# A change to a kernel

A Trainium2 kernel in Tile for eight cores. Each change is traced through the code before it is run; then its result is given, and at the end why.

## The inputs

From the reference program:

~~~python
kernel_name = 'mk_seq_postln_d1_jaxref_r4_80aa3b'
~~~

The reference program's inputs, by name, type and shape, before any split over the cores:

~~~text
L0_attn_x: bfloat16 [8, 512, 256]
L0_attn_ln1_w: bfloat16 [256]
L0_attn_ln1_b: bfloat16 [256]
L0_attn_Wqk: bfloat16 [64, 256]
L0_attn_bqk: bfloat16 [64]
L0_attn_Wv: bfloat16 [512, 256]
L0_attn_bv: bfloat16 [512]
L0_attn_Wg: bfloat16 [512, 256]
L0_attn_bg: bfloat16 [512]
L0_attn_Wo: bfloat16 [256, 512]
L0_attn_bo: bfloat16 [256]
L0_attn_ln2_w: bfloat16 [256]
L0_attn_ln2_b: bfloat16 [256]
L0_attn_gamma: bfloat16 [4, 64]
L0_attn_beta: bfloat16 [4, 64]
L0_attn_pos_emb: bfloat16 [65]
L0_ffn_Wfc_s: bfloat16 [256, 1024]
L0_ffn_bfc_s: bfloat16 [1024]
L0_ffn_Wproj_s: bfloat16 [1024, 256]
L0_ffn_bproj_s: bfloat16 [256]
L0_ffn_Wr: bfloat16 [256, 8]
L0_ffn_Wfc: bfloat16 [8, 256, 1024]
L0_ffn_bfc: bfloat16 [8, 1024]
L0_ffn_Wproj: bfloat16 [8, 1024, 256]
L0_ffn_bproj: bfloat16 [8, 256]
~~~

## The kernel

This version passes the check below.

~~~python
import contextlib
import numpy as np
import ml_dtypes
import concourse.bass as bass
from concourse import mybir
AF = mybir.ActivationFunctionType
OP = mybir.AluOpType
BF = mybir.dt.bfloat16
F32 = mybir.dt.float32
F16 = mybir.dt.float16
U32 = mybir.dt.uint32
I32 = mybir.dt.int32
E = mybir.EngineType
def input_shard_spec():
    return {"L0_attn_x": (("core_a", "core_b", "hbm"), None, None)}
def _consts():
    P = 128
    r = np.arange(P)
    ident = np.eye(P, dtype=np.float32)
    swap = np.where(r < 64, r, 64 + (r - 64 + 32) % 64)
    perm = np.zeros((P, P), np.float32)
    perm[swap, r] = 1.0
    ff = (r[:, None] % 64 == r[None, :] % 64).astype(np.float32)
    flip = np.zeros((P, P), np.float32)
    flip[r, (r // 64) * 64 + 63 - r % 64] = 1.0
    ones = np.ones((P, P), np.float32)
    ut = (r[:, None] < r[None, :]).astype(np.float32)
    half = 32
    pos = np.arange(512, dtype=np.float32)
    inv = (np.float32(10000.0) ** (-np.arange(half, dtype=np.float32) / np.float32(half))).astype(np.float32)
    sinu = pos[:, None] * inv[None, :]
    sin, cos = np.sin(sinu).T, np.cos(sinu).T
    cs = np.concatenate([cos, cos, -sin, sin], 0)
    a = np.concatenate([ident, perm], 1).astype(ml_dtypes.bfloat16)
    cen = np.eye(256, dtype=np.float32) - np.float32(1 / 256)
    cen = np.concatenate([cen[:P], cen[P:]], 1)
    b = np.concatenate([ff, flip, cs, ones, ut, cen], 1).astype(ml_dtypes.bfloat16)
    iota2 = np.broadcast_to(np.arange(1024)[None], (P, 1024))
    iotat = np.broadcast_to(np.arange(512)[None], (P, 512))
    aux = np.zeros((P, 4, 4))
    aux[:, :, 0] = r[:, None] + 128 * np.arange(4)[None]
    h = np.concatenate([iota2, iotat, aux.reshape(P, 16)], 1).astype(np.float16)
    iota8 = np.broadcast_to(np.arange(8)[None], (P, 8))
    slotid = r[:, None] + 128 * np.arange(8)[None]
    f = np.concatenate([iota8, slotid], 1).astype(np.float32)
    return a, b, h, f
def kernel(tc, ins, outs):
    nc = tc.nc
    out = outs[0]
    I = {k.replace("L0_attn_", "").replace("L0_ffn_", "f_"): v for k, v in ins.items()}
    cd = [nc.inline_tensor(v, name=f"k_consts{i}") for i, v in enumerate(_consts())]
    rdram = nc.dram_tensor("k_rel", [1, 128], BF)
    V, S, G, T = nc.vector, nc.scalar, nc.gpsimd, nc.tensor
    def row2(ap):
        return ap.rearrange("(r c) -> r c", c=128)
    with (
        tc.sbuf_pool(name="w", bufs=1) as wp,
        tc.sbuf_pool(name="sb", bufs=2) as sb,
        tc.psum_pool(name="ps", bufs=1) as ps,
        contextlib.ExitStack() as es,
    ):
        def W(shape, dt, name):
            return wp.tile(shape, dt, name=name)
        def mm(shape=(128, 512), dt=F32):
            return ps.tile(list(shape), dt, name="mm", tag="mm", bufs=4)
        def tp(shape=(128, 1024), dt=BF):
            return ps.tile(list(shape), dt, name="tp", tag="tp", bufs=2)
        es.enter_context(tc.manual_schedule())
        vecA = W([32, 128], BF, "vecA")
        V.memset(vecA[:], 0.0)
        wu = W([128, 512], BF, "wu")
        V.memset(wu[:], 0.0)
        brow = W([1, 1024], BF, "brow")
        neghalf = W([128, 4], F32, "neghalf")
        G.memset(neghalf[:], -0.5)
        q, q2 = nc.sync, nc.scalar
        x = W([128, 4, 256], BF, "x")
        ca = W([128, 256], BF, "ca")
        pe = W([1, 65], BF, "pe")
        wqk = W([128, 256], BF, "wqk")
        wv = W([128, 4, 256], BF, "wv")
        wg = W([128, 4, 256], BF, "wg")
        wo = W([128, 2, 512], BF, "wo")
        w2 = W([128, 256], BF, "w2")
        cb = W([128, 1536], BF, "cb")
        xs = I["x"][0].rearrange("(c p) d -> p c d", p=128)
        q.dma_start(out=x[:, 0:2, :], in_=xs[:, 0:2, :])
        q2.dma_start(out=ca[:], in_=cd[0][:, :])
        q.dma_start(out=x[:, 2:4, :], in_=xs[:, 2:4, :])
        q.dma_start(out=wqk[:], in_=bass.AP(tensor=I["Wqk"], offset=0, ap=[[0, 2], [256, 64], [1, 256]]))
        q2.dma_start(out=vecA[9:11], in_=row2(I["ln1_w"]))
        q2.dma_start(out=vecA[11:13], in_=row2(I["ln1_b"]))
        q2.dma_start(out=vecA[0:1, 0:64], in_=I["bqk"][None, :])
        q.dma_start(out=vecA[1:5, 0:64], in_=I["gamma"][:, :])
        q.dma_start(out=vecA[5:9, 0:64], in_=I["beta"][:, :])
        q.dma_start(out=wv[:], in_=I["Wv"].rearrange("(c p) d -> p c d", p=128))
        q.dma_start(out=vecA[13:17], in_=row2(I["bg"]))
        q.dma_start(out=vecA[17:19], in_=row2(I["bo"]))
        S.preload_act_table_set("silu_and_others")
        ident, perm = ca[:, 0:128], ca[:, 128:256]
        q.dma_start(out=wg[:], in_=I["Wg"].rearrange("(c p) d -> p c d", p=128))
        q.dma_start(out=cb[:], in_=cd[1][:, :])
        q.dma_start(out=pe[:], in_=I["pos_emb"][None, :])
        q.dma_start(out=w2[:], in_=I["ln2_w"][None, :].to_broadcast([128, 256]))
        q.dma_start(out=brow[0:1, 0:512], in_=I["bv"][None, :])
        q.dma_start(out=wo[:], in_=I["Wo"].rearrange("(c p) d -> p c d", p=128))
        ff, flip, cs = cb[:, 0:128], cb[:, 128:256], cb[:, 256:768]
        ones, ut, cen = cb[:, 768:896], cb[:, 896:1024], cb[:, 1024:1536].rearrange("p (k d) -> p k d", k=2)
        b2 = W([128, 256], BF, "b2")
        q.dma_start(out=b2[:], in_=I["ln2_b"][None, :].to_broadcast([128, 256]))
        rel = W([1, 128], BF, "rel")
        G.tensor_copy(rel[:], pe[:, 32:33].to_broadcast([1, 128]))
        G.tensor_copy(rel[:, 63:96], pe[:, 0:33])
        G.tensor_copy(rel[:, 31:63], pe[:, 32:0:-1])
        q.dma_start(out=rdram[0:1, 0:128], in_=rel[:, 0:128])
        vecB = W([88, 128], BF, "vecB")
        q.dma_start(out=vecB[64:72], in_=row2(I["f_bfc_s"]))
        q.dma_start(out=vecB[0:64], in_=I["f_bfc"].rearrange("e (r c) -> (e r) c", c=128))
        q.dma_start(out=vecB[72:88], in_=I["f_bproj"].rearrange("e (r c) -> (e r) c", c=128))
        hank = W([128, 64], BF, "hank")
        q.dma_start(out=hank[:], in_=bass.AP(tensor=rdram, offset=0, ap=[[0, 2], [1, 64], [1, 64]]))
        q.dma_start(out=brow[0:1, 768:1024], in_=I["f_bproj_s"][None, :])
        wr = W([128, 2, 8], BF, "wr")
        q.dma_start(out=wr[:], in_=I["f_Wr"].rearrange("(c p) e -> p c e", p=128))
        ch = W([128, 1552], F16, "ch")
        cf = W([128, 16], F32, "cf")
        iota, iotat, aux = ch[:, 0:1024], ch[:, 1024:1536], ch[:, 1536:1552].rearrange("p (c a) -> p c a", c=4)
        iota8, slotid = cf[:, 0:8], cf[:, 8:16]
        wfc, wpj = [], []
        srcs = [(I["f_Wfc_s"], I["f_Wproj_s"])] + [(I["f_Wfc"][e], I["f_Wproj"][e]) for e in range(8)]
        for e in range(9):
            a = W([128, 2, 1024], BF, f"wfc{e}")
            q.dma_start(out=a[:], in_=srcs[e][0].rearrange("(c p) h -> p c h", p=128))
            if e == 0:
                q.dma_start(out=cf[:], in_=cd[3][:, :])
                q.dma_start(out=ch[:], in_=cd[2][:, :])
            b = W([128, 8, 256], BF, f"wpj{e}")
            q.dma_start(out=b[:], in_=srcs[e][1].rearrange("(c p) h -> p c h", p=128))
            wfc.append(a)
            wpj.append(b)
        big = W([128, 8, 1024], BF, "big")
        vg = W([128, 8, 512], BF, "vg")
        xga = W([128, 2, 1536], BF, "xga")
        yTa = W([128, 2, 1536], BF, "yTa")
        yte = [W([128, 2, 512], BF, f"yte{i}") for i in range(3)]
        def bn(c, src, st, mv):
            V.bn_stats(st[:, c, :], src)
            V.bn_aggr(mv[:, c, :], st[:, c, :])
        def rstd(mv, cs_):
            n = cs_.stop - cs_.start
            ve = sb.tile([128, n], F32, name="ve", bufs=4)
            V.tensor_scalar(ve[:], mv[:, cs_, 1], 1e-5, None, OP.add)
            rs = sb.tile([128, n], F32, name="rs", bufs=8)
            G.tensor_tensor(rs[:], ve[:], neghalf[:, 0:n], OP.pow)
            return rs
        def transp(dst, blocks, idn, eng):
            t = tp()
            for n, b in enumerate(blocks):
                T.transpose(t[:, 128 * n : 128 * n + 128], b, ident if idn is None else idn)
            eng(dst, t[:, : 128 * len(blocks)])
        def flat(t):
            return t[:].rearrange("p a b -> p (a b)")
        def warm(n, after=None):
            p = tp((128, 512), F32)
            if after is not None:
                T.matmul(p[0:2, 0:2], after, after, start=True, stop=True)
            for _ in range(n):
                T.matmul(p[:], wu[:, 0:128], wu[:], start=True, stop=True)
        warm(10)
        st = W([128, 4, 6], F32, "st1")
        mv = W([128, 4, 2], F32, "mv1")
        xn = W([128, 4, 256], BF, "xn")
        rss = []
        for h in range(2):
            for c in (2 * h, 2 * h + 1):
                bn(c, x[:, c, :], st, mv)
            rss.append(rstd(mv, slice(2 * h, 2 * h + 2)))
        wqkT = W([128, 2, 128], BF, "wqkT")
        transp(flat(wqkT), [wqk[:, 128 * k : 128 * k + 128] for k in range(2)], perm, S.copy)
        wvT = W([128, 2, 512], BF, "wvT")
        transp(flat(wvT), [wv[:, j, 128 * k : 128 * k + 128] for k in range(2) for j in range(4)], None, S.copy)
        for c in range(4):
            V.tensor_scalar(xn[:, c, :], x[:, c, :], mv[:, c, 0:1], rss[c // 2][:, c % 2 : c % 2 + 1], OP.subtract, OP.mult)
            if c == 1:
                V.tensor_copy(vecA[0:9, 64:96], vecA[0:9, 32:64])
                V.tensor_copy(vecA[0:9, 96:128], vecA[0:9, 0:32])
        cA = W([128, 32], F32, "cA")
        xT = W([128, 2, 512], BF, "xT")
        t = tp()
        T.transpose(t[:, 0:32], vecA[:], ident[0:32, 0:32])
        V.tensor_copy(cA[:], t[:, 0:32])
        for k in range(2):
            t = tp((128, 512))
            for c in range(4):
                T.transpose(t[:, 128 * c : 128 * c + 128], xn[:, c, 128 * k : 128 * k + 128], ident)
            if k == 0:
                V.tensor_scalar(xT[:, k, :], t[:], cA[:, 9 + k : 10 + k], cA[:, 11 + k : 12 + k], OP.mult, OP.add)
            else:
                S.activation(xT[:, k, :], t[:], AF.Identity, scale=cA[:, 9 + k : 10 + k], bias=cA[:, 11 + k : 12 + k])
        im = W([128, 2, 512], BF, "im")
        G.tensor_copy(im[:, :, 0:256], cen)
        G.tensor_tensor(im[:, :, 256:512], cen, w2[:, None, :].to_broadcast([128, 2, 256]), OP.mult)
        bob = W([128, 2], BF, "bob")
        G.tensor_copy(bob[:], cA[:, 17:19])
        u_ps = mm()
        for k in range(2):
            T.matmul(u_ps[:], wqkT[:, k, :], xT[:, k, :], start=k == 0, stop=k == 1)
        u = W([128, 512], BF, "u")
        S.activation(u[:], u_ps[:], AF.Silu, bias=cA[:, 0:1])
        TT = {}
        def head(h):
            tt = W([128, 512], BF, f"T{h}")
            V.tensor_scalar(tt[:], u[:], cA[:, 1 + h : 2 + h], cA[:, 5 + h : 6 + h], OP.mult, OP.add)
            V.tensor_tensor(tt[:], tt[:], cs, OP.mult)
            TT[h] = tt
        v = vg[:, 0:4, :]
        gT = vg[:, 4:8, :]
        def val(c):
            p = mm()
            for k in range(2):
                T.matmul(p[:], xT[:, k, 128 * c : 128 * c + 128], wvT[:, k, :], start=k == 0, stop=False)
            T.matmul(p[:], ones[0:1, :], brow[:, 0:512], start=False, stop=True)
            S.activation(v[:, c, :], p[:], AF.Silu)
        wgT = W([128, 2, 512], BF, "wgT")
        def gate(j):
            p = mm()
            for k in range(2):
                T.matmul(p[:], wgT[:, k, 128 * j : 128 * j + 128], xT[:, k, :], start=k == 0, stop=k == 1)
            S.activation(gT[:, j, :], p[:], AF.Silu, bias=cA[:, 13 + j : 14 + j])
        transp(flat(wgT), [wg[:, j, 128 * k : 128 * k + 128] for k in range(2) for j in range(4)], None, V.tensor_copy)
        head(2)
        val(0)
        val(1)
        head(0)
        kf = W([128, 512], BF, "kf")
        kfp = mm()
        T.matmul(kfp[:], ff, TT[2][:], start=True, stop=True)
        val(2)
        S.copy(kf[:], kfp[:])
        head(3)
        val(3)
        bias = W([128, 128], F32, "bias")
        V.memset(bias[:], -1e30)
        bp = tp((128, 64), F32)
        T.matmul(bp[:], flip, hank[:], start=True, stop=True)
        V.tensor_copy(bias[0:64, 0:64], bp[0:64])
        V.tensor_copy(bias[64:128, 64:128], bp[64:128])
        p = mm()
        for c in range(4):
            s_ = slice(128 * c, 128 * c + 128)
            T.matmul(p[:, s_], kf[:, s_], TT[0][:, s_], start=True, stop=True)
        z = W([128, 4, 128], F32, "z")
        V.scalar_tensor_tensor(z[:], p[:].rearrange("p (a b) -> p a b", a=4), 1.0 / 64, bias[:, None, :].to_broadcast([128, 4, 128]), OP.mult, OP.add)
        at = W([128, 4, 128], BF, "at")
        V.scalar_tensor_tensor(at[:], z[:], 0.0, z[:], OP.max, OP.mult)
        lk = W([128, 4, 128], BF, "lk")
        p = mm()
        for c in range(4):
            s_ = slice(128 * c, 128 * c + 128)
            T.matmul(p[:, s_], TT[3][:, s_], ff, start=True, stop=True)
        S.copy(flat(lk), p[:])
        gate(0)
        kvp = mm()
        for c in range(4):
            T.matmul(kvp[:], lk[:, c, :], v[:, c, :], start=c == 0, stop=c == 3)
        kv = W([128, 512], BF, "kv")
        S.mul(kv[:], kvp[:], 1.0 / 512)
        head(1)
        woT = W([128, 4, 512], BF, "woT")
        def wot(j):
            p = tp((128, 512), F32)
            for k in range(2):
                T.matmul(p[:], wo[:, k, 128 * j : 128 * j + 128], im[:, k, :], start=k == 0, stop=k == 1)
            S.copy(woT[:, j, :], p[:])
        for j in range(1, 4):
            gate(j)
        wot(0)
        wot(1)
        S.preload_act_table_set("gelu_apprx_tanh_and_others")
        gd = W([128, 4, 512], BF, "gd")
        for j in range(4):
            p = mm()
            T.matmul(p[:], kv[:, 128 * j : 128 * j + 128], TT[1][:], start=True, stop=False)
            for c in range(4):
                T.matmul(p[:, 128 * c : 128 * c + 128], v[:, c, 128 * j : 128 * j + 128], at[:, c, :], start=False, stop=c == 3)
            V.tensor_tensor(gd[:, j, :], p[:], gT[:, j, :], OP.mult)
            if j < 2:
                wot(2 + j)
        p = tp((1, 512), F32)
        for k in range(2):
            T.matmul(p[:], bob[:, k : k + 1], im[:, k, :], start=k == 0, stop=k == 1)
        brow2 = W([1, 512], BF, "brow2")
        S.copy(brow2[:], p[:])
        cB = W([128, 88], F32, "cB")
        t = tp()
        T.transpose(t[:, 0:88], vecB[:], ident[0:88, 0:88])
        S.copy(cB[:], t[:, 0:88])
        xb = W([128, 4, 256], F32, "xb")
        G.tensor_tensor(xb[:], x[:], b2[:, None, :].to_broadcast([128, 4, 256]), OP.add)
        x2 = wv
        x2T = wvT
        y1 = W([128, 4, 256], F32, "y1")
        sq = W([128, 256], F32, "sq")
        st2, mv2 = W([128, 4, 6], F32, "st2"), W([128, 4, 2], F32, "mv2")
        st3, mv3 = W([128, 4, 6], F32, "st3"), W([128, 4, 2], F32, "mv3")
        rsq, rs3, aos = [None] * 2, [None] * 2, [None] * 4
        def outproj(c):
            ao = aos[c] = mm()
            for j in range(4):
                T.matmul(ao[:], gd[:, j, 128 * c : 128 * c + 128], woT[:, j, :], start=j == 0, stop=False)
            T.matmul(ao[:], ones[0:1, :], brow2[:], start=False, stop=True)
            if c % 2:
                S.activation(sq[:], ao[:, 0:256], AF.Square, scale=1.0 / 16, accum_out=mv2[:, c, 1:2])
            else:
                bn(c, ao[:, 0:256], st2, mv2)
        def resid(c):
            V.scalar_tensor_tensor(y1[:, c, :], aos[c][:, 256:512], rsq[c // 2][:, c % 2 : c % 2 + 1], xb[:, c, :], OP.mult, OP.add)
        def norm(c):
            V.tensor_scalar(x2[:, c, :], y1[:, c, :], mv3[:, c, 0:1], rs3[c // 2][:, c % 2 : c % 2 + 1], OP.subtract, OP.mult)
        def x2t(h):
            t = tp((128, 2, 256))
            for i in range(2):
                for k in range(2):
                    T.transpose(t[:, k, 128 * i : 128 * i + 128], x2[:, 2 * h + i, 128 * k : 128 * k + 128], ident)
            S.copy(x2T[:, :, 256 * h : 256 * h + 256], t[:])
        outproj(0)
        outproj(1)
        rsq[0] = rstd(mv2, slice(0, 2))
        outproj(2)
        outproj(3)
        resid(0)
        resid(1)
        rsq[1] = rstd(mv2, slice(2, 4))
        warm(6)
        bn(0, y1[:, 0, :], st3, mv3)
        bn(1, y1[:, 1, :], st3, mv3)
        rs3[0] = rstd(mv3, slice(0, 2))
        resid(2)
        resid(3)
        warm(4, rsq[1][:])
        bn(2, y1[:, 2, :], st3, mv3)
        norm(0)
        norm(1)
        warm(3, rs3[0][:])
        x2t(0)
        bn(3, y1[:, 3, :], st3, mv3)
        rs3[1] = rstd(mv3, slice(2, 4))
        norm(2)
        norm(3)
        warm(4)
        x2t(1)
        lg = tp((128, 4, 8), F32)
        for c in range(4):
            for k in range(2):
                T.matmul(lg[:, c, :], x2T[:, k, 128 * c : 128 * c + 128], wr[:, k, :], start=k == 0, stop=k == 1)
        hs = big[:, 0:4, :].rearrange("p a (b f) -> p (a b) f", f=512)
        def shared_fc(j):
            p = mm()
            for k in range(2):
                T.matmul(p[:], wfc[0][:, k, 128 * j : 128 * j + 128], x2T[:, k, :], start=k == 0, stop=k == 1)
            S.activation(hs[:, j, :], p[:], AF.Gelu_apprx_tanh, bias=cB[:, 64 + j : 65 + j])
        for j in range(5):
            shared_fc(j)
        mx = W([128, 4, 8], F32, "mx")
        mi = W([128, 4, 8], U32, "mi")
        for c in range(4):
            V.max(mx[:, c, :], lg[:, c, :])
        for c in range(4):
            V.max_index(mi[:, c, :], mx[:, c, :], lg[:, c, :])
        ef = W([128, 4, 2], F32, "ef")
        V.tensor_copy(ef[:], mi[:, :, 0:2])
        i8 = iota8[:, None, None, :].to_broadcast([128, 4, 2, 8])
        eb = ef[:, :, :, None].to_broadcast([128, 4, 2, 8])
        mk = W([128, 2, 4, 2, 8], BF, "mk")
        V.tensor_tensor(mk[:, 0], i8, eb, OP.is_equal)
        V.tensor_tensor(mk[:, 1], i8, eb, OP.is_gt)
        sel = W([128, 2, 4, 8], BF, "sel")
        mkf = mk[:].rearrange("p t c i e -> p (t c) i e")
        V.tensor_tensor(sel[:].rearrange("p t c e -> p (t c) e"), mkf[:, :, 0, :], mkf[:, :, 1, :], OP.add)
        d = W([128, 4], F32, "d")
        V.tensor_tensor(d[:], mx[:, :, 0], mx[:, :, 1], OP.subtract)
        th = W([128, 4], F32, "th")
        S.activation(th[:], d[:], AF.Tanh, scale=0.5)
        rk = tp((128, 6, 8), F32)
        for c in range(4):
            for c2 in range(4):
                T.matmul(rk[:, c, :], ones, sel[:, 1, c2, :], start=c2 == 0, stop=False)
            for c2 in range(c):
                T.matmul(rk[:, c, :], ones, sel[:, 0, c2, :], start=False, stop=False)
            T.matmul(rk[:, c, :], ut, sel[:, 0, c, :], start=False, stop=True)
        for c in range(4):
            T.matmul(rk[:, 4:6, :], ones, sel[:, :, c, :], start=c == 0, stop=c == 3)
        tmp = W([128, 4, 2, 8], F32, "tmp")
        V.tensor_tensor(tmp[:], mk[:, 0], rk[:, 0:4, None, :].to_broadcast([128, 4, 2, 8]), OP.mult)
        sl = W([128, 4, 2], F32, "sl")
        V.tensor_reduce(sl[:], tmp[:], axis=mybir.AxisListType.X, op=OP.add)
        ssum, sdif = W([128, 4], F32, "ssum"), W([128, 4], F32, "sdif")
        V.tensor_tensor(ssum[:], sl[:, :, 0], sl[:, :, 1], OP.add)
        G.tensor_copy(aux[:, :, 1], sl[:, :, 0])
        G.tensor_copy(aux[:, :, 2], th[:])
        G.tensor_scalar(aux[:, :, 3], th[:], -0.5, 0.5, OP.mult, OP.add)
        Pm = big[:, 4:8, :].bitcast(F16)
        pa = [sb.tile([128, 1024], F16, name="pa", bufs=3) for _ in range(3)]
        shared_fc(5)
        shared_fc(6)
        shared_fc(7)
        for c in (2, 3):
            S.activation(pa[c - 1][:], iota, AF.Abs, bias=ssum[:, c : c + 1], scale=-2.0)
        for c in range(2):
            V.tensor_scalar(pa[0][:], iota, sl[:, c, 0:1], None, OP.is_equal)
            V.tensor_scalar(Pm[:, c, :], iota, sl[:, c, 1:2], None, OP.is_equal)
            V.tensor_tensor(Pm[:, c, :], Pm[:, c, :], pa[0][:], OP.add)
            if c == 0:
                V.tensor_tensor(sdif[:], sl[:, :, 0], sl[:, :, 1], OP.subtract)
                V.scalar_tensor_tensor(sdif[:], sdif[:], -1.0, sdif[:], OP.mult, OP.max)
                cnt = W([1, 16], I32, "cnt")
                V.tensor_scalar(cnt[:, 0:8], rk[0:1, 4, :], 1.0, None, OP.max)
                V.tensor_copy(cnt[:, 8:16], rk[0:1, 5, :])
        for c in (2, 3):
            V.tensor_scalar(Pm[:, c, :], pa[c - 1][:], sdif[:, c : c + 1], None, OP.is_equal)
        G.memset(xga[:, :, 1024:1536], 0.0)
        for t in yte:
            G.memset(t[:], 0.0)
        acc = ps.tile([128, 4, 256], F32, name="acc", bufs=1)
        for h in range(2):
            T.matmul(acc[:, 2 * h : 2 * h + 2, :], ones[0:1, :], brow[:, None, 768:1024].to_broadcast([1, 2, 256]), start=True, stop=False, skip_group_check=True)
        def shared_proj(c):
            for k in range(2):
                yield T.matmul(acc[:, c, 128 * k : 128 * k + 128], x2T[:, k, 128 * c : 128 * c + 128], ident, start=False, stop=False, skip_group_check=True)
            for j in range(8):
                yield T.matmul(acc[:, c, :], hs[:, j, 128 * c : 128 * c + 128], wpj[0][:, j, :], start=False, stop=False, skip_group_check=True)
        for c in range(2):
            for _ in shared_proj(c):
                pass
        filler = (m for c in (2, 3) for m in shared_proj(c))
        gp = [[mm() for k in range(2)] for s in range(2)]
        for c in range(4):
            for s in range(2):
                for k in range(2):
                    T.matmul(gp[s][k][:], x2[:, c, 128 * k : 128 * k + 128], Pm[:, c, 512 * s : 512 * s + 512], start=c == 0, stop=c == 3)
        for s in range(2):
            for k in range(2):
                (S.copy if k else V.tensor_copy)(xga[:, k, 512 * s : 512 * s + 512], gp[s][k][:])
        ax_ps = tp((128, 8, 4), F32)
        for b in range(8):
            for c in range(4):
                T.matmul(ax_ps[:, b, :], Pm[:, c, 128 * b : 128 * b + 128], aux[:, c, :], start=c == 0, stop=c == 3)
        ax = W([128, 8, 4], F32, "ax")
        why = "counts of at most 512 tokens, clamped to at least 1 on the device"
        vals = []
        for h in range(2):
            _, vv = nc.values_load_multi_w_load_instructions(cnt[0:1, 4 * h : 4 * h + 4], engines=(E.PE, E.Activation, E.DVE), min_val=1, max_val=512, skip_runtime_bounds_check_because=why)
            vals += list(vv)
        why = "sums of the counts of at most 1024 pairs"
        offs = []
        for h in range(2):
            _, vv = nc.values_load_multi_w_load_instructions(cnt[0:1, 8 + 4 * h : 12 + 4 * h], engines=(E.DVE,), min_val=0, max_val=1024, skip_runtime_bounds_check_because=why)
            offs += list(vv)
        for e in range(8):
            for eng in (T, S, V):
                eng.move_shape([eng.shape_register(e)], [[(1, vals[e])]])
        tc.no_sync_barrier()
        xge, hTs, pp = [None] * 8, [None] * 8, [None] * 8
        def fetch(e):
            if e == 0:
                xge[e] = xga
                return
            t = sb.tile([128, 2, 512], BF, name="xge", bufs=3)
            V.tensor_copy(t[:], xga[:, :, bass.ds(offs[e], 512)])
            xge[e] = t
        def fc(e, j):
            pr, ar = T.shape_register(e), S.shape_register(e)
            if j == 0:
                hTs[e] = sb.tile([128, 8, 512], BF, name="hT")
            p = mm()
            for k in range(2):
                T.matmul(p[:].shape_from_register(pr), wfc[1 + e][:, k, 128 * j : 128 * j + 128], xge[e][:, k, 0:512].shape_from_register(pr), start=k == 0, stop=k == 1)
            S.activation(hTs[e][:, j, :].shape_from_register(ar), p[:].shape_from_register(ar), AF.Gelu_apprx_tanh, bias=cB[:, 8 * e + j : 8 * e + j + 1])
        def proj(e, j):
            pr = T.shape_register(e)
            if j == 0:
                pp[e] = [tp((128, 512), F32) for k in range(2)]
            for k in range(2):
                T.matmul(pp[e][k][:].shape_from_register(pr), wpj[1 + e][:, j, 128 * k : 128 * k + 128], hTs[e][:, j, :].shape_from_register(pr), start=j == 0, stop=j == 7)
        def collect(e):
            dr = V.shape_register(e)
            dst = yTa if e == 0 else yte[e % 3]
            for k in range(2):
                V.tensor_scalar(dst[:, k, 0:512].shape_from_register(dr), pp[e][k][:].shape_from_register(dr), cB[:, 72 + 2 * e + k : 73 + 2 * e + k], None, OP.add)
            if e > 0:
                V.tensor_copy(yTa[:, :, bass.ds(offs[e], 512)], dst[:])
        fetch(0)
        fetch(1)
        V.tensor_copy(ax[:], ax_ps[:])
        gt = W([128, 8], F32, "gt")
        V.tensor_tensor(gt[:], ax[:, :, 1], slotid, OP.is_equal)
        V.tensor_tensor(gt[:], gt[:], ax[:, :, 2], OP.mult)
        V.tensor_tensor(gt[:], gt[:], ax[:, :, 3], OP.add)
        Gm = vg
        fetch(2)
        for j in range(8):
            fc(0, j)
            for _ in range(2):
                next(filler, None)
        for e in range(8):
            for j in range(8):
                if e < 7:
                    fc(e + 1, j)
                proj(e, j)
                if e == 0:
                    next(filler, None)
            if e + 3 < 8:
                fetch(e + 3)
            G.tensor_scalar(Gm[:, e, :], iotat, ax[:, e, 0:1], gt[:, e : e + 1], OP.is_equal, OP.mult)
            collect(e)
        y = gd[:].rearrange("p a (b d) -> p (a b) d", d=256)
        for b in range(4):
            t = mm((128, 512), BF)
            for i in range(2):
                for k in range(2):
                    s_ = 256 * b + 128 * i
                    T.transpose(t[:, 256 * i + 128 * k : 256 * i + 128 * k + 128], yTa[:, k, s_ : s_ + 128], ident)
            (S.copy if b % 2 else V.tensor_copy)(y[:, 2 * b : 2 * b + 2, :].rearrange("p a b -> p (a b)"), t[:])
        mine = wg
        st4, mv4 = W([128, 4, 6], F32, "st4"), W([128, 4, 2], F32, "mv4")
        for h in range(2):
            for c in (2 * h, 2 * h + 1):
                for b in range(8):
                    T.matmul(acc[:, c, :], Gm[:, b, 128 * c : 128 * c + 128], y[:, b, :], start=False, stop=b == 7, skip_group_check=True)
            for c in (2 * h, 2 * h + 1):
                bn(c, acc[:, c, :], st4, mv4)
            rs = rstd(mv4, slice(2 * h, 2 * h + 2))
            for i in range(2):
                c = 2 * h + i
                V.tensor_scalar(mine[:, c, :], acc[:, c, :], mv4[:, c, 0:1], rs[:, i : i + 1], OP.subtract, OP.mult)
        es.close()
        every = big
        with tc.collective(replica_groups=[list(range(8))], shared_outs=[every[:]], sems=1) as cc:
            (recv,) = cc.sems
            cc.remote_dma_broadcast_einops(every[:], mine[:].rearrange("p a b -> p (a b)"), remote_sem=recv, repeat="R p f -> S p R f")
            cc.wait_inc(recv, 16, acquire=[every[:]])
        for r in range(8):
            (nc.sync if r % 2 else nc.scalar).dma_start(out=out[r].rearrange("(c p) d -> p c d", p=128), in_=every[:, r, :].rearrange("p (c d) -> p c d", c=4))
~~~

## The check

Each version is built for the chip and then run in the instruction-level simulator with its race detector on. The run must end, and the outputs must be finite and agree with the reference within bounds. A version can fail by a data race, a semaphore race, a deadlock, NaN or inf, wrong values, a read of memory that it has not written, or a refusal by the build. The simulator fills memory that was never written with NaN and refuses most reads of bytes that still belong to an earlier tile. Tile gives a tile its slot at its first write; tiles of one tag take their slots in the order in which the code first writes them, while other ready work may be reordered; a deadlock over slots is found when the kernel is built.

## Change 1, to the kernel above

~~~diff
--- before.py
+++ after.py
@@ -31,10 +31,13 @@
     sinu = pos[:, None] * inv[None, :]
     sin, cos = np.sin(sinu).T, np.cos(sinu).T
     cs = np.concatenate([cos, cos, -sin, sin], 0)
-    a = np.concatenate([ident, perm], 1).astype(ml_dtypes.bfloat16)
+    one0 = np.zeros((P, P), np.float32)
+    one0[0] = 1.0
     cen = np.eye(256, dtype=np.float32) - np.float32(1 / 256)
     cen = np.concatenate([cen[:P], cen[P:]], 1)
-    b = np.concatenate([ff, flip, cs, ones, ut, cen], 1).astype(ml_dtypes.bfloat16)
+    a = np.concatenate([ident, perm], 1).astype(ml_dtypes.bfloat16)
+    cen = cen.astype(ml_dtypes.bfloat16)
+    b = np.concatenate([ff, flip, cs, ones, ut, one0], 1).astype(ml_dtypes.bfloat16)
     iota2 = np.broadcast_to(np.arange(1024)[None], (P, 1024))
     iotat = np.broadcast_to(np.arange(512)[None], (P, 512))
     aux = np.zeros((P, 4, 4))
@@ -43,7 +46,7 @@
     iota8 = np.broadcast_to(np.arange(8)[None], (P, 8))
     slotid = r[:, None] + 128 * np.arange(8)[None]
     f = np.concatenate([iota8, slotid], 1).astype(np.float32)
-    return a, b, h, f
+    return a, b, h, f, cen
 def kernel(tc, ins, outs):
     nc = tc.nc
     out = outs[0]
@@ -70,10 +73,11 @@
         V.memset(vecA[:], 0.0)
         wu = W([128, 512], BF, "wu")
         V.memset(wu[:], 0.0)
-        brow = W([1, 1024], BF, "brow")
         neghalf = W([128, 4], F32, "neghalf")
         G.memset(neghalf[:], -0.5)
-        q, q2 = nc.sync, nc.scalar
+        brow = W([128, 1280], BF, "brow")
+        G.memset(brow[:], 0.0)
+        q, q2, q3 = nc.sync, nc.scalar, nc.sync
         x = W([128, 4, 256], BF, "x")
         ca = W([128, 256], BF, "ca")
         pe = W([1, 65], BF, "pe")
@@ -82,56 +86,56 @@
         wg = W([128, 4, 256], BF, "wg")
         wo = W([128, 2, 512], BF, "wo")
         w2 = W([128, 256], BF, "w2")
-        cb = W([128, 1536], BF, "cb")
+        cen = W([128, 2, 256], BF, "cen")
+        cb = W([128, 1152], BF, "cb")
         xs = I["x"][0].rearrange("(c p) d -> p c d", p=128)
         q.dma_start(out=x[:, 0:2, :], in_=xs[:, 0:2, :])
         q2.dma_start(out=ca[:], in_=cd[0][:, :])
         q.dma_start(out=x[:, 2:4, :], in_=xs[:, 2:4, :])
-        q.dma_start(out=wqk[:], in_=bass.AP(tensor=I["Wqk"], offset=0, ap=[[0, 2], [256, 64], [1, 256]]))
         q2.dma_start(out=vecA[9:11], in_=row2(I["ln1_w"]))
         q2.dma_start(out=vecA[11:13], in_=row2(I["ln1_b"]))
+        q.dma_start(out=wqk[:], in_=bass.AP(tensor=I["Wqk"], offset=0, ap=[[0, 2], [256, 64], [1, 256]]))
         q2.dma_start(out=vecA[0:1, 0:64], in_=I["bqk"][None, :])
         q.dma_start(out=vecA[1:5, 0:64], in_=I["gamma"][:, :])
         q.dma_start(out=vecA[5:9, 0:64], in_=I["beta"][:, :])
-        q.dma_start(out=wv[:], in_=I["Wv"].rearrange("(c p) d -> p c d", p=128))
+        q.dma_start(out=vecA[17:19], in_=row2(I["bo"]))
         q.dma_start(out=vecA[13:17], in_=row2(I["bg"]))
-        q.dma_start(out=vecA[17:19], in_=row2(I["bo"]))
         S.preload_act_table_set("silu_and_others")
         ident, perm = ca[:, 0:128], ca[:, 128:256]
+        q.dma_start(out=wv[:], in_=I["Wv"].rearrange("(c p) d -> p c d", p=128))
+        q.dma_start(out=wo[:], in_=I["Wo"].rearrange("(c p) d -> p c d", p=128))
+        q.dma_start(out=cen[:].rearrange("p k d -> p (k d)"), in_=cd[4][:, :])
+        q.dma_start(out=w2[:], in_=I["ln2_w"][None, :].to_broadcast([128, 256]))
         q.dma_start(out=wg[:], in_=I["Wg"].rearrange("(c p) d -> p c d", p=128))
         q.dma_start(out=cb[:], in_=cd[1][:, :])
+        q.dma_start(out=brow[0:1, 0:512], in_=I["bv"][None, :])
         q.dma_start(out=pe[:], in_=I["pos_emb"][None, :])
-        q.dma_start(out=w2[:], in_=I["ln2_w"][None, :].to_broadcast([128, 256]))
-        q.dma_start(out=brow[0:1, 0:512], in_=I["bv"][None, :])
-        q.dma_start(out=wo[:], in_=I["Wo"].rearrange("(c p) d -> p c d", p=128))
         ff, flip, cs = cb[:, 0:128], cb[:, 128:256], cb[:, 256:768]
-        ones, ut, cen = cb[:, 768:896], cb[:, 896:1024], cb[:, 1024:1536].rearrange("p (k d) -> p k d", k=2)
+        ones, ut, one0 = cb[:, 768:896], cb[:, 896:1024], cb[:, 1024:1152]
         b2 = W([128, 256], BF, "b2")
         q.dma_start(out=b2[:], in_=I["ln2_b"][None, :].to_broadcast([128, 256]))
         rel = W([1, 128], BF, "rel")
-        G.tensor_copy(rel[:], pe[:, 32:33].to_broadcast([1, 128]))
-        G.tensor_copy(rel[:, 63:96], pe[:, 0:33])
-        G.tensor_copy(rel[:, 31:63], pe[:, 32:0:-1])
-        q.dma_start(out=rdram[0:1, 0:128], in_=rel[:, 0:128])
         vecB = W([88, 128], BF, "vecB")
         q.dma_start(out=vecB[64:72], in_=row2(I["f_bfc_s"]))
         q.dma_start(out=vecB[0:64], in_=I["f_bfc"].rearrange("e (r c) -> (e r) c", c=128))
         q.dma_start(out=vecB[72:88], in_=I["f_bproj"].rearrange("e (r c) -> (e r) c", c=128))
-        hank = W([128, 64], BF, "hank")
-        q.dma_start(out=hank[:], in_=bass.AP(tensor=rdram, offset=0, ap=[[0, 2], [1, 64], [1, 64]]))
-        q.dma_start(out=brow[0:1, 768:1024], in_=I["f_bproj_s"][None, :])
+        q.dma_start(out=brow[0:1, 1024:1280], in_=I["f_bproj_s"][None, :])
         wr = W([128, 2, 8], BF, "wr")
         q.dma_start(out=wr[:], in_=I["f_Wr"].rearrange("(c p) e -> p c e", p=128))
         ch = W([128, 1552], F16, "ch")
         cf = W([128, 16], F32, "cf")
         iota, iotat, aux = ch[:, 0:1024], ch[:, 1024:1536], ch[:, 1536:1552].rearrange("p (c a) -> p c a", c=4)
         iota8, slotid = cf[:, 0:8], cf[:, 8:16]
+        hank = W([128, 64], BF, "hank")
         wfc, wpj = [], []
         srcs = [(I["f_Wfc_s"], I["f_Wproj_s"])] + [(I["f_Wfc"][e], I["f_Wproj"][e]) for e in range(8)]
         for e in range(9):
             a = W([128, 2, 1024], BF, f"wfc{e}")
+            if e == 0:
+                q.dma_start(out=rdram[0:1, 0:128], in_=rel[:, 0:128])
             q.dma_start(out=a[:], in_=srcs[e][0].rearrange("(c p) h -> p c h", p=128))
             if e == 0:
+                q.dma_start(out=hank[:], in_=bass.AP(tensor=rdram, offset=0, ap=[[0, 2], [1, 64], [1, 64]]))
                 q.dma_start(out=cf[:], in_=cd[3][:, :])
                 q.dma_start(out=ch[:], in_=cd[2][:, :])
             b = W([128, 8, 256], BF, f"wpj{e}")
@@ -166,7 +170,7 @@
                 T.matmul(p[0:2, 0:2], after, after, start=True, stop=True)
             for _ in range(n):
                 T.matmul(p[:], wu[:, 0:128], wu[:], start=True, stop=True)
-        warm(10)
+        warm(11)
         st = W([128, 4, 6], F32, "st1")
         mv = W([128, 4, 2], F32, "mv1")
         xn = W([128, 4, 256], BF, "xn")
@@ -175,38 +179,44 @@
             for c in (2 * h, 2 * h + 1):
                 bn(c, x[:, c, :], st, mv)
             rss.append(rstd(mv, slice(2 * h, 2 * h + 2)))
+        G.tensor_copy(rel[:], pe[:, 32:33].to_broadcast([1, 128]))
+        G.tensor_copy(rel[:, 63:96], pe[:, 0:33])
+        G.tensor_copy(rel[:, 31:63], pe[:, 32:0:-1])
         wqkT = W([128, 2, 128], BF, "wqkT")
         transp(flat(wqkT), [wqk[:, 128 * k : 128 * k + 128] for k in range(2)], perm, S.copy)
-        wvT = W([128, 2, 512], BF, "wvT")
-        transp(flat(wvT), [wv[:, j, 128 * k : 128 * k + 128] for k in range(2) for j in range(4)], None, S.copy)
         for c in range(4):
             V.tensor_scalar(xn[:, c, :], x[:, c, :], mv[:, c, 0:1], rss[c // 2][:, c % 2 : c % 2 + 1], OP.subtract, OP.mult)
-            if c == 1:
-                V.tensor_copy(vecA[0:9, 64:96], vecA[0:9, 32:64])
-                V.tensor_copy(vecA[0:9, 96:128], vecA[0:9, 0:32])
+        V.tensor_copy(vecA[0:9, 64:96], vecA[0:9, 32:64])
+        V.tensor_copy(vecA[0:9, 96:128], vecA[0:9, 0:32])
         cA = W([128, 32], F32, "cA")
         xT = W([128, 2, 512], BF, "xT")
+        xtp = [mm((128, 512), BF) for k in range(2)]
+        for c in range(4):
+            for k in range(2):
+                T.transpose(xtp[k][:, 128 * c : 128 * c + 128], xn[:, c, 128 * k : 128 * k + 128], ident)
         t = tp()
         T.transpose(t[:, 0:32], vecA[:], ident[0:32, 0:32])
         V.tensor_copy(cA[:], t[:, 0:32])
         for k in range(2):
-            t = tp((128, 512))
-            for c in range(4):
-                T.transpose(t[:, 128 * c : 128 * c + 128], xn[:, c, 128 * k : 128 * k + 128], ident)
-            if k == 0:
-                V.tensor_scalar(xT[:, k, :], t[:], cA[:, 9 + k : 10 + k], cA[:, 11 + k : 12 + k], OP.mult, OP.add)
-            else:
-                S.activation(xT[:, k, :], t[:], AF.Identity, scale=cA[:, 9 + k : 10 + k], bias=cA[:, 11 + k : 12 + k])
-        im = W([128, 2, 512], BF, "im")
-        G.tensor_copy(im[:, :, 0:256], cen)
-        G.tensor_tensor(im[:, :, 256:512], cen, w2[:, None, :].to_broadcast([128, 2, 256]), OP.mult)
-        bob = W([128, 2], BF, "bob")
-        G.tensor_copy(bob[:], cA[:, 17:19])
+            V.tensor_scalar(xT[:, k, :], xtp[k][:], cA[:, 9 + k : 10 + k], cA[:, 11 + k : 12 + k], OP.mult, OP.add)
+        wvT = W([128, 2, 512], BF, "wvT")
+        transp(flat(wvT), [wv[:, j, 128 * k : 128 * k + 128] for k in range(2) for j in range(4)], None, S.copy)
         u_ps = mm()
         for k in range(2):
             T.matmul(u_ps[:], wqkT[:, k, :], xT[:, k, :], start=k == 0, stop=k == 1)
         u = W([128, 512], BF, "u")
         S.activation(u[:], u_ps[:], AF.Silu, bias=cA[:, 0:1])
+        im = W([128, 2, 256], BF, "im")
+        V.tensor_tensor(im[:], cen[:], w2[:, None, :].to_broadcast([128, 2, 256]), OP.mult)
+        bob = W([128, 2], BF, "bob")
+        V.tensor_copy(bob[:], cA[:, 17:19])
+        woT = W([128, 4, 512], BF, "woT")
+        def wot(j, eng):
+            p = tp((128, 512), F32)
+            for i, m in enumerate((cen, im)):
+                for k in range(2):
+                    T.matmul(p[:, 256 * i : 256 * i + 256], wo[:, k, 128 * j : 128 * j + 128], m[:, k, :], start=k == 0, stop=k == 1)
+            eng(woT[:, j, :], p[:])
         TT = {}
         def head(h):
             tt = W([128, 512], BF, f"T{h}")
@@ -219,7 +229,7 @@
             p = mm()
             for k in range(2):
                 T.matmul(p[:], xT[:, k, 128 * c : 128 * c + 128], wvT[:, k, :], start=k == 0, stop=False)
-            T.matmul(p[:], ones[0:1, :], brow[:, 0:512], start=False, stop=True)
+            T.matmul(p[:], one0, brow[:, 0:512], start=False, stop=True)
             S.activation(v[:, c, :], p[:], AF.Silu)
         wgT = W([128, 2, 512], BF, "wgT")
         def gate(j):
@@ -227,17 +237,18 @@
             for k in range(2):
                 T.matmul(p[:], wgT[:, k, 128 * j : 128 * j + 128], xT[:, k, :], start=k == 0, stop=k == 1)
             S.activation(gT[:, j, :], p[:], AF.Silu, bias=cA[:, 13 + j : 14 + j])
-        transp(flat(wgT), [wg[:, j, 128 * k : 128 * k + 128] for k in range(2) for j in range(4)], None, V.tensor_copy)
+        wot(0, V.tensor_copy)
+        val(0)
         head(2)
-        val(0)
         val(1)
         head(0)
         kf = W([128, 512], BF, "kf")
         kfp = mm()
         T.matmul(kfp[:], ff, TT[2][:], start=True, stop=True)
+        S.copy(kf[:], kfp[:])
         val(2)
-        S.copy(kf[:], kfp[:])
         head(3)
+        transp(flat(wgT), [wg[:, j, 128 * k : 128 * k + 128] for k in range(2) for j in range(4)], None, V.tensor_copy)
         val(3)
         bias = W([128, 128], F32, "bias")
         V.memset(bias[:], -1e30)
@@ -266,17 +277,8 @@
         kv = W([128, 512], BF, "kv")
         S.mul(kv[:], kvp[:], 1.0 / 512)
         head(1)
-        woT = W([128, 4, 512], BF, "woT")
-        def wot(j):
-            p = tp((128, 512), F32)
-            for k in range(2):
-                T.matmul(p[:], wo[:, k, 128 * j : 128 * j + 128], im[:, k, :], start=k == 0, stop=k == 1)
-            S.copy(woT[:, j, :], p[:])
         for j in range(1, 4):
             gate(j)
-        wot(0)
-        wot(1)
-        S.preload_act_table_set("gelu_apprx_tanh_and_others")
         gd = W([128, 4, 512], BF, "gd")
         for j in range(4):
             p = mm()
@@ -284,17 +286,18 @@
             for c in range(4):
                 T.matmul(p[:, 128 * c : 128 * c + 128], v[:, c, 128 * j : 128 * j + 128], at[:, c, :], start=False, stop=c == 3)
             V.tensor_tensor(gd[:, j, :], p[:], gT[:, j, :], OP.mult)
-            if j < 2:
-                wot(2 + j)
-        p = tp((1, 512), F32)
-        for k in range(2):
-            T.matmul(p[:], bob[:, k : k + 1], im[:, k, :], start=k == 0, stop=k == 1)
-        brow2 = W([1, 512], BF, "brow2")
-        S.copy(brow2[:], p[:])
+            if j < 3:
+                wot(1 + j, S.copy)
+        p = tp((128, 512), F32)
+        for i, m in enumerate((cen, im)):
+            for k in range(2):
+                T.matmul(p[0:1, 256 * i : 256 * i + 256], bob[:, k : k + 1], m[:, k, :], start=k == 0, stop=k == 1)
+        S.copy(brow[0:1, 512:1024], p[0:1, :])
         cB = W([128, 88], F32, "cB")
         t = tp()
         T.transpose(t[:, 0:88], vecB[:], ident[0:88, 0:88])
         S.copy(cB[:], t[:, 0:88])
+        S.preload_act_table_set("gelu_apprx_tanh_and_others")
         xb = W([128, 4, 256], F32, "xb")
         G.tensor_tensor(xb[:], x[:], b2[:, None, :].to_broadcast([128, 4, 256]), OP.add)
         x2 = wv
@@ -303,18 +306,22 @@
         sq = W([128, 256], F32, "sq")
         st2, mv2 = W([128, 4, 6], F32, "st2"), W([128, 4, 2], F32, "mv2")
         st3, mv3 = W([128, 4, 6], F32, "st3"), W([128, 4, 2], F32, "mv3")
-        rsq, rs3, aos = [None] * 2, [None] * 2, [None] * 4
-        def outproj(c):
-            ao = aos[c] = mm()
-            for j in range(4):
-                T.matmul(ao[:], gd[:, j, 128 * c : 128 * c + 128], woT[:, j, :], start=j == 0, stop=False)
-            T.matmul(ao[:], ones[0:1, :], brow2[:], start=False, stop=True)
-            if c % 2:
-                S.activation(sq[:], ao[:, 0:256], AF.Square, scale=1.0 / 16, accum_out=mv2[:, c, 1:2])
-            else:
-                bn(c, ao[:, 0:256], st2, mv2)
+        rsq, rs3 = [None] * 2, [None] * 2
+        aoc = [None] * 2
+        aow = [None] * 2
+        def outproj(h):
+            for i, dst in ((0, aoc), (1, aow)):
+                ao = dst[h] = mm((128, 2, 256))
+                for c in (2 * h, 2 * h + 1):
+                    T.matmul(ao[:, c % 2, :], one0, brow[:, 512 + 256 * i : 768 + 256 * i], start=True, stop=False)
+                    for j in range(4):
+                        T.matmul(ao[:, c % 2, :], gd[:, j, 128 * c : 128 * c + 128], woT[:, j, 256 * i : 256 * i + 256], start=False, stop=j == 3)
+            ao = aoc[h]
+            S.activation(sq[:], ao[:, 1, :], AF.Square, scale=1.0 / 16, accum_out=mv2[:, 2 * h + 1, 1:2])
+            bn(2 * h, ao[:, 0, :], st2, mv2)
+            rsq[h] = rstd(mv2, slice(2 * h, 2 * h + 2))
         def resid(c):
-            V.scalar_tensor_tensor(y1[:, c, :], aos[c][:, 256:512], rsq[c // 2][:, c % 2 : c % 2 + 1], xb[:, c, :], OP.mult, OP.add)
+            V.scalar_tensor_tensor(y1[:, c, :], aow[c // 2][:, c % 2, :], rsq[c // 2][:, c % 2 : c % 2 + 1], xb[:, c, :], OP.mult, OP.add)
         def norm(c):
             V.tensor_scalar(x2[:, c, :], y1[:, c, :], mv3[:, c, 0:1], rs3[c // 2][:, c % 2 : c % 2 + 1], OP.subtract, OP.mult)
         def x2t(h):
@@ -325,12 +332,8 @@
             S.copy(x2T[:, :, 256 * h : 256 * h + 256], t[:])
         outproj(0)
         outproj(1)
-        rsq[0] = rstd(mv2, slice(0, 2))
-        outproj(2)
-        outproj(3)
         resid(0)
         resid(1)
-        rsq[1] = rstd(mv2, slice(2, 4))
         warm(6)
         bn(0, y1[:, 0, :], st3, mv3)
         bn(1, y1[:, 1, :], st3, mv3)
@@ -347,7 +350,8 @@
         rs3[1] = rstd(mv3, slice(2, 4))
         norm(2)
         norm(3)
-        warm(4)
+        warm(5)
+        warm(2, rs3[1][:])
         x2t(1)
         lg = tp((128, 4, 8), F32)
         for c in range(4):
@@ -359,7 +363,7 @@
             for k in range(2):
                 T.matmul(p[:], wfc[0][:, k, 128 * j : 128 * j + 128], x2T[:, k, :], start=k == 0, stop=k == 1)
             S.activation(hs[:, j, :], p[:], AF.Gelu_apprx_tanh, bias=cB[:, 64 + j : 65 + j])
-        for j in range(5):
+        for j in range(3):
             shared_fc(j)
         mx = W([128, 4, 8], F32, "mx")
         mi = W([128, 4, 8], U32, "mi")
@@ -401,9 +405,8 @@
         G.tensor_scalar(aux[:, :, 3], th[:], -0.5, 0.5, OP.mult, OP.add)
         Pm = big[:, 4:8, :].bitcast(F16)
         pa = [sb.tile([128, 1024], F16, name="pa", bufs=3) for _ in range(3)]
-        shared_fc(5)
-        shared_fc(6)
-        shared_fc(7)
+        for j in range(3, 8):
+            shared_fc(j)
         for c in (2, 3):
             S.activation(pa[c - 1][:], iota, AF.Abs, bias=ssum[:, c : c + 1], scale=-2.0)
         for c in range(2):
@@ -421,31 +424,18 @@
         G.memset(xga[:, :, 1024:1536], 0.0)
         for t in yte:
             G.memset(t[:], 0.0)
-        acc = ps.tile([128, 4, 256], F32, name="acc", bufs=1)
+        acc = [ps.tile([128, 2, 256], F32, name=f"acc{h}", bufs=1) for h in range(2)]
         for h in range(2):
-            T.matmul(acc[:, 2 * h : 2 * h + 2, :], ones[0:1, :], brow[:, None, 768:1024].to_broadcast([1, 2, 256]), start=True, stop=False, skip_group_check=True)
+            T.matmul(acc[h][:], one0, brow[:, None, 1024:1280].to_broadcast([128, 2, 256]), start=True, stop=False, skip_group_check=True)
         def shared_proj(c):
             for k in range(2):
-                yield T.matmul(acc[:, c, 128 * k : 128 * k + 128], x2T[:, k, 128 * c : 128 * c + 128], ident, start=False, stop=False, skip_group_check=True)
+                yield T.matmul(acc[c // 2][:, c % 2, 128 * k : 128 * k + 128], x2T[:, k, 128 * c : 128 * c + 128], ident, start=False, stop=False, skip_group_check=True)
             for j in range(8):
-                yield T.matmul(acc[:, c, :], hs[:, j, 128 * c : 128 * c + 128], wpj[0][:, j, :], start=False, stop=False, skip_group_check=True)
+                yield T.matmul(acc[c // 2][:, c % 2, :], hs[:, j, 128 * c : 128 * c + 128], wpj[0][:, j, :], start=False, stop=False, skip_group_check=True)
         for c in range(2):
             for _ in shared_proj(c):
                 pass
         filler = (m for c in (2, 3) for m in shared_proj(c))
-        gp = [[mm() for k in range(2)] for s in range(2)]
-        for c in range(4):
-            for s in range(2):
-                for k in range(2):
-                    T.matmul(gp[s][k][:], x2[:, c, 128 * k : 128 * k + 128], Pm[:, c, 512 * s : 512 * s + 512], start=c == 0, stop=c == 3)
-        for s in range(2):
-            for k in range(2):
-                (S.copy if k else V.tensor_copy)(xga[:, k, 512 * s : 512 * s + 512], gp[s][k][:])
-        ax_ps = tp((128, 8, 4), F32)
-        for b in range(8):
-            for c in range(4):
-                T.matmul(ax_ps[:, b, :], Pm[:, c, 128 * b : 128 * b + 128], aux[:, c, :], start=c == 0, stop=c == 3)
-        ax = W([128, 8, 4], F32, "ax")
         why = "counts of at most 512 tokens, clamped to at least 1 on the device"
         vals = []
         for h in range(2):
@@ -460,6 +450,19 @@
             for eng in (T, S, V):
                 eng.move_shape([eng.shape_register(e)], [[(1, vals[e])]])
         tc.no_sync_barrier()
+        gp = [[mm() for k in range(2)] for s in range(2)]
+        for c in range(4):
+            for s in range(2):
+                for k in range(2):
+                    T.matmul(gp[s][k][:], x2[:, c, 128 * k : 128 * k + 128], Pm[:, c, 512 * s : 512 * s + 512], start=c == 0, stop=c == 3)
+        for s in range(2):
+            for k in range(2):
+                (S.copy if k else V.tensor_copy)(xga[:, k, 512 * s : 512 * s + 512], gp[s][k][:])
+        ax_ps = tp((128, 8, 4), F32)
+        for b in range(8):
+            for c in range(4):
+                T.matmul(ax_ps[:, b, :], Pm[:, c, 128 * b : 128 * b + 128], aux[:, c, :], start=c == 0, stop=c == 3)
+        ax = W([128, 8, 4], F32, "ax")
         xge, hTs, pp = [None] * 8, [None] * 8, [None] * 8
         def fetch(e):
             if e == 0:
@@ -503,10 +506,11 @@
             for _ in range(2):
                 next(filler, None)
         for e in range(8):
-            for j in range(8):
-                if e < 7:
+            for j in range(10):
+                if e < 7 and j < 8:
                     fc(e + 1, j)
-                proj(e, j)
+                if j > 1:
+                    proj(e, j - 2)
                 if e == 0:
                     next(filler, None)
             if e + 3 < 8:
@@ -526,13 +530,13 @@
         for h in range(2):
             for c in (2 * h, 2 * h + 1):
                 for b in range(8):
-                    T.matmul(acc[:, c, :], Gm[:, b, 128 * c : 128 * c + 128], y[:, b, :], start=False, stop=b == 7, skip_group_check=True)
+                    T.matmul(acc[c // 2][:, c % 2, :], Gm[:, b, 128 * c : 128 * c + 128], y[:, b, :], start=False, stop=b == 7, skip_group_check=True)
             for c in (2 * h, 2 * h + 1):
-                bn(c, acc[:, c, :], st4, mv4)
+                bn(c, acc[c // 2][:, c % 2, :], st4, mv4)
             rs = rstd(mv4, slice(2 * h, 2 * h + 2))
             for i in range(2):
                 c = 2 * h + i
-                V.tensor_scalar(mine[:, c, :], acc[:, c, :], mv4[:, c, 0:1], rs[:, i : i + 1], OP.subtract, OP.mult)
+                V.tensor_scalar(mine[:, c, :], acc[c // 2][:, c % 2, :], mv4[:, c, 0:1], rs[:, i : i + 1], OP.subtract, OP.mult)
         es.close()
         every = big
         with tc.collective(replica_groups=[list(range(8))], shared_outs=[every[:]], sems=1) as cc:
~~~

### Trace

1. Hunks in order.
   - `_consts`: adds `one0` (row 0 ones); `cen` becomes a fifth constant, `cd[4]`.
   - `brow` grows from [1,1024] to [128,1280] with a GpSimd memset; `q3` is unused.
   - `cen` gets its own tile; `cb` shrinks to 1152 columns; the load DMAs are reordered.
   - The three `G.tensor_copy(rel...)` lines leave the load section. The `rdram` store and `hank` load move into the `e == 0` trip of the weight loop.
   - `warm(11)`; the `rel` copies reappear after the `rss` loop.
   - `xT` goes through two `mm` tiles `xtp`; `wvT` comes later; `im` becomes [128,2,256]; `wot` is rewritten and moved.
   - `val` uses `one0`; the `wgT`, `kf` and gelu preload lines move; `brow2` becomes `brow[0:1, 512:1024]`.
   - `outproj(h)` uses split tiles `aoc`/`aow`; some warm calls and `shared_fc` trips are redistributed.
   - `acc` splits into two tiles; register loads and the barrier move before the `gp` matmuls; `proj` lags `fc` by two.

2. Constants. `b` concatenates 128+128+512+128+128+128 = 1152 columns, matching `cb` and the slice `cb[:, 1024:1152]`. `cd[4]` is [128,512], and `cen[:].rearrange("p k d -> p (k d)")` is 2·256 = 512. The shapes agree.

3. Bias rows. Do garbage rows of `brow` reach a K=128 matmul? `G.memset(brow[:], 0.0)` covers all partitions and columns before the DMAs to columns 0:512 and 1024:1280 and the `S.copy` to 512:1024. Rows 1..127 are zero in both `one0` and `brow`, so the product is row 0 alone. This closes on the memset line.

4. Who writes `rel` before its first read? In the old text the order was the three copies, then `q.dma_start(out=rdram[0:1, 0:128], in_=rel[:, 0:128])`. In the new text `rel = W([1, 128], BF, "rel")` is followed directly by the `vecB` loads. The weight loop then runs trip e=0: `a = W(...)`, and then `q.dma_start(out=rdram[0:1, 0:128], in_=rel[:, 0:128])`.
   The copies `G.tensor_copy(rel[:], pe[:, 32:33]...)`, `rel[:, 63:96]` and `rel[:, 31:63]` stand after the `rss` loop. That loop comes after all nine weight trips, the definitions of `bn` and `rstd`, and `warm(11)`.

5. Could the dependency tracker still order the store after the copies? Dependencies come from tile access history in trace order. When the store is traced, `rel` has no earlier writer, so no read-after-write edge arises. The later copies meet an earlier reader, so the edge they obtain is write-after-read: copies wait for the store, the reverse of what is needed.
   `tc.manual_schedule()` was entered before these lines, and the store is written on the sync queue ahead of `wfc0`; no printed line moves it behind the copies. No memset of `rel` exists, and the tile has a name and slot of its own in the `bufs=1` pool. The DMA therefore reads 256 bytes never written, and the question ends in a fault.

6. Where the fault would spread: `hank` loads from `rdram` with steps [0,2],[1,64],[1,64], then `T.matmul(bp[:], flip, hank[:], ...)`, then `bias`, `z` and `at`. Unwritten SBUF is NaN in the simulator, so NaN would follow, but the DMA's read itself comes earlier. Since Tile gives a slot at first write, this read also precedes the tile's slot. It is a read of memory never written on any schedule of the printed lines.

7. PSUM space: `mm` has 4 banks, `tp` 2, `acc0` and `acc1` one each ([128,2,256] fp32 = 2048 bytes). The total is 8 of 8, as before.

8. Slots of `mm`. `xtp` takes two and `u_ps` a third; `xtp` is read by the two `V.tensor_scalar` lines, which free it. In `outproj(0)` and `outproj(1)`, `aoc[0]`, `aow[0]`, `aoc[1]`, `aow[1]` take all four. Next comes `shared_fc(0)`, after `resid(0..3)`, which read the `aow` tiles; the `aoc` readers are traced inside `outproj`. No cycle forms.

9. Accumulation bits in shared banks. In `outproj`, c=0 finishes (j==3) before c=1 issues `start=True` into the other half. The Trainium skill's PSUM page says `first_mm` clears bits over the bank and not data, so the finished half keeps its values. `wot` runs i=0 to its end before i=1, likewise. For `acc[h]`, one start covers all 512 columns and every later matmul has `start=False`. These places are sound.

10. The lagged `proj`. For e=0, j runs 0..9: `fc(1, j)` for j<8, and `proj(0, j-2)` for j=2..9, with indices 0..7. `hTs[0]` was filled by the eight `fc(0, j)` calls. At e=3, `fc(4, 0)` takes the `hT` slot of e=2, whose last `proj(2, 7)` was issued in the previous trip. `pp[0]` needs both `tp` slots; `ax_ps` is read out by `V.tensor_copy(ax[:], ax_ps[:])` before the trips. `collect(e)` reads `pp[e]` before the next trip's pair. It closes there.

11. Registers. `cnt` is written by `V.tensor_scalar(cnt[:, 0:8], ...)` and `V.tensor_copy(cnt[:, 8:16], ...)`, both above the relocated loads. The move only places the `gp` and `ax_ps` work after the barrier.

12. `bob` rows: `p[0:1, ...]` is written across 512 columns and `S.copy(brow[0:1, 512:1024], p[0:1, :])` reads the same row, before `outproj`. `woT` 0..3 are written by `wot(0)` and `wot(1 + j)` for j<3, also before. The widths agree.

13. Weighing. Steps 7 to 12 show no fault. Steps 4 and 5 show a certain one: the store to `rdram` reads `rel` ahead of every writer. The forecast is a read of never-written memory. A builder rejection of a read before allocation is a lesser possibility, and NaN on the way would be the consequence if the read were allowed.

Verdict before the run: it reads memory that it has not written, or goes out of bounds (chance of passing: 3 in 100).

### Result

The version read memory that it had not written, or went out of bounds.

~~~text
concourse.bass_interp.WorkerFailure: Worker process crashed during simulation: 1 (exit code 1), 2 (exit code 1), 3 (exit code 1), 4 (exit code 1), 5 (exit code 1), 6 (exit code 1), 7 (exit code 1), 8 (exit code 1)
Worker 1 raised RuntimeError: Attempt to read data for sbuf tensor rel_145 (id: 21) accessed memory that's uninitialized
(The other workers' errors are in this exception's `raised`, and on stderr.)
~~~

## Trying a fix

Steps 4 and 5 found it: the uninitialized sbuf tensor `rel_145` of worker 1's message is `rel`, stored to `rdram` before its three copies. The copies must be traced first. Placing them just before the store keeps the store and `hank` load around `wfc0`.

~~~diff
--- before.py
+++ after.py
@@ -133,4 +133,7 @@
             a = W([128, 2, 1024], BF, f"wfc{e}")
             if e == 0:
+                G.tensor_copy(rel[:], pe[:, 32:33].to_broadcast([1, 128]))
+                G.tensor_copy(rel[:, 63:96], pe[:, 0:33])
+                G.tensor_copy(rel[:, 31:63], pe[:, 32:0:-1])
                 q.dma_start(out=rdram[0:1, 0:128], in_=rel[:, 0:128])
             q.dma_start(out=a[:], in_=srcs[e][0].rearrange("(c p) h -> p c h", p=128))
@@ -180,7 +183,4 @@
                 bn(c, x[:, c, :], st, mv)
             rss.append(rstd(mv, slice(2 * h, 2 * h + 2)))
-        G.tensor_copy(rel[:], pe[:, 32:33].to_broadcast([1, 128]))
-        G.tensor_copy(rel[:, 63:96], pe[:, 0:33])
-        G.tensor_copy(rel[:, 31:63], pe[:, 32:0:-1])
         wqkT = W([128, 2, 128], BF, "wqkT")
         transp(flat(wqkT), [wqk[:, 128 * k : 128 * k + 128] for k in range(2)], perm, S.copy)
~~~

The `pe` load is traced before the copies, and the first copy fills all 128 columns of `rel`, so the store now follows its writers. GpSimd takes the copies ahead of the `rstd` powers; they wait only for the `pe` load, so no cycle arises. No space is added. The remaining risk is a second fault in the rewritten PSUM work that the early crash hid; the slots and accumulation groups there appear sound. Chance of passing: 93 in 100.

The patched version passed the check.

The run confirms that the store now finds `rel` written, and the rest of the change passed with it; the patched version was not run on a chip. The patch cures the fault by restoring the missing read-after-write order. It gives up the copies' place behind the two `rstd` calls of the `rss` loop: those powers now follow copies that wait for `pe`. Moving the store and the `hank` load below the copies would be another place to mend.

## Why change 1 failed

The rule comes from Tile's tracking by access history: of a tile's writers, a read waits only for those traced before it, and a writer traced later can only be held behind that read. Before the change the three copies stood directly above the store, which protected it.

A chip would be harmed too: the store would send whatever SBUF held to `rdram`, and `hank`, `bp`, `bias` and `z` would carry it into the attention weights (not run).

The trace in hindsight. The forecast was right, by the true cause. Steps 4 and 5 decided it, and both hold. Step 6 correctly put the read ahead of any NaN.

The result settles the doubt in step 13 about a builder refusal: the build passed and the simulator stopped. The patched version keeps the changes of steps 7 to 12 and passed with them, so the read of `rel` hid no second fault that this check finds.

To carry over. When a diff moves a tile's writers and its reading DMA separately, compare their new places in code order, because Tile makes a read wait only for writers traced before it.
